# One-hot production rescheduled with a fifth slot, and the output row folded into the h2 buffer

A Trainium2 kernel in raw Bass, reviewed for correctness before it was run.

## The reference

~~~python
import numpy as np
import jax
import jax.numpy as jnp
def _softmax(x, axis=-1):
    return jax.nn.softmax(x, axis=axis)
def _gelu(x):
    return jax.nn.gelu(x, approximate=True)
def _silu(x):
    return jax.nn.silu(x)
def _sigmoid(x):
    return jax.nn.sigmoid(x)
def _layernorm(x, axis=-1, eps=1e-05):
    m = jnp.mean(x, axis=axis, keepdims=True)
    v = jnp.var(x, axis=axis, keepdims=True)
    return (x - m) / jnp.sqrt(v + eps)
def _scatter_add(tgt, idx, src, axis=0):
    return tgt.at[idx].add(src)
def _segment_sum(src, seg, n):
    return jax.ops.segment_sum(src, seg, n)
kernel_name = 'mk_dlrm_tower_d1_rec_r8_db6373'
def setup_inputs(seed: int=0):
    np.random.seed(seed)
    _w = jnp.asarray
    def _rec_inputs():
        import jax
        import jax.numpy as jnp
        _tk = jax.random.key(seed)
        dense_ctx = jax.random.normal(jax.random.fold_in(_tk, 190), (2048, 16), jnp.float32)
        ids = jnp.stack([jax.random.randint(jax.random.fold_in(_tk, 200 + f), (2048,), 0, v, jnp.int32) for f, v in enumerate([1000, 12500, 1250, 1250, 12500, 125000, 125000, 125000, 12500, 1250, 1000, 12500, 12500, 12500, 125000, 125000, 1250, 125000, 12500, 12500, 12500, 12500, 1250, 1250, 1000, 12500, 12500, 1250, 1250, 12500, 1000, 12500, 12500, 12500, 1000, 12500, 1250, 1250, 1000, 1000])], axis=1)
        tbl_0 = 0.05 * jax.random.normal(jax.random.fold_in(_tk, 500 + 0), (1000, 32), jnp.float32)
        tbl_1 = 0.05 * jax.random.normal(jax.random.fold_in(_tk, 500 + 1), (12500, 32), jnp.float32)
        tbl_2 = 0.05 * jax.random.normal(jax.random.fold_in(_tk, 500 + 2), (1250, 32), jnp.float32)
        tbl_3 = 0.05 * jax.random.normal(jax.random.fold_in(_tk, 500 + 3), (1250, 32), jnp.float32)
        tbl_4 = 0.05 * jax.random.normal(jax.random.fold_in(_tk, 500 + 4), (12500, 32), jnp.float32)
        tbl_5 = 0.05 * jax.random.normal(jax.random.fold_in(_tk, 500 + 5), (125000, 32), jnp.float32)
        tbl_6 = 0.05 * jax.random.normal(jax.random.fold_in(_tk, 500 + 6), (125000, 32), jnp.float32)
        tbl_7 = 0.05 * jax.random.normal(jax.random.fold_in(_tk, 500 + 7), (125000, 32), jnp.float32)
        tbl_8 = 0.05 * jax.random.normal(jax.random.fold_in(_tk, 500 + 8), (12500, 32), jnp.float32)
        tbl_9 = 0.05 * jax.random.normal(jax.random.fold_in(_tk, 500 + 9), (1250, 32), jnp.float32)
        tbl_10 = 0.05 * jax.random.normal(jax.random.fold_in(_tk, 500 + 10), (1000, 32), jnp.float32)
        tbl_11 = 0.05 * jax.random.normal(jax.random.fold_in(_tk, 500 + 11), (12500, 32), jnp.float32)
        tbl_12 = 0.05 * jax.random.normal(jax.random.fold_in(_tk, 500 + 12), (12500, 32), jnp.float32)
        tbl_13 = 0.05 * jax.random.normal(jax.random.fold_in(_tk, 500 + 13), (12500, 32), jnp.float32)
        tbl_14 = 0.05 * jax.random.normal(jax.random.fold_in(_tk, 500 + 14), (125000, 32), jnp.float32)
        tbl_15 = 0.05 * jax.random.normal(jax.random.fold_in(_tk, 500 + 15), (125000, 32), jnp.float32)
        tbl_16 = 0.05 * jax.random.normal(jax.random.fold_in(_tk, 500 + 16), (1250, 32), jnp.float32)
        tbl_17 = 0.05 * jax.random.normal(jax.random.fold_in(_tk, 500 + 17), (125000, 32), jnp.float32)
        tbl_18 = 0.05 * jax.random.normal(jax.random.fold_in(_tk, 500 + 18), (12500, 32), jnp.float32)
        tbl_19 = 0.05 * jax.random.normal(jax.random.fold_in(_tk, 500 + 19), (12500, 32), jnp.float32)
        tbl_20 = 0.05 * jax.random.normal(jax.random.fold_in(_tk, 500 + 20), (12500, 32), jnp.float32)
        tbl_21 = 0.05 * jax.random.normal(jax.random.fold_in(_tk, 500 + 21), (12500, 32), jnp.float32)
        tbl_22 = 0.05 * jax.random.normal(jax.random.fold_in(_tk, 500 + 22), (1250, 32), jnp.float32)
        tbl_23 = 0.05 * jax.random.normal(jax.random.fold_in(_tk, 500 + 23), (1250, 32), jnp.float32)
        tbl_24 = 0.05 * jax.random.normal(jax.random.fold_in(_tk, 500 + 24), (1000, 32), jnp.float32)
        tbl_25 = 0.05 * jax.random.normal(jax.random.fold_in(_tk, 500 + 25), (12500, 32), jnp.float32)
        tbl_26 = 0.05 * jax.random.normal(jax.random.fold_in(_tk, 500 + 26), (12500, 32), jnp.float32)
        tbl_27 = 0.05 * jax.random.normal(jax.random.fold_in(_tk, 500 + 27), (1250, 32), jnp.float32)
        tbl_28 = 0.05 * jax.random.normal(jax.random.fold_in(_tk, 500 + 28), (1250, 32), jnp.float32)
        tbl_29 = 0.05 * jax.random.normal(jax.random.fold_in(_tk, 500 + 29), (12500, 32), jnp.float32)
        tbl_30 = 0.05 * jax.random.normal(jax.random.fold_in(_tk, 500 + 30), (1000, 32), jnp.float32)
        tbl_31 = 0.05 * jax.random.normal(jax.random.fold_in(_tk, 500 + 31), (12500, 32), jnp.float32)
        tbl_32 = 0.05 * jax.random.normal(jax.random.fold_in(_tk, 500 + 32), (12500, 32), jnp.float32)
        tbl_33 = 0.05 * jax.random.normal(jax.random.fold_in(_tk, 500 + 33), (12500, 32), jnp.float32)
        tbl_34 = 0.05 * jax.random.normal(jax.random.fold_in(_tk, 500 + 34), (1000, 32), jnp.float32)
        tbl_35 = 0.05 * jax.random.normal(jax.random.fold_in(_tk, 500 + 35), (12500, 32), jnp.float32)
        tbl_36 = 0.05 * jax.random.normal(jax.random.fold_in(_tk, 500 + 36), (1250, 32), jnp.float32)
        tbl_37 = 0.05 * jax.random.normal(jax.random.fold_in(_tk, 500 + 37), (1250, 32), jnp.float32)
        tbl_38 = 0.05 * jax.random.normal(jax.random.fold_in(_tk, 500 + 38), (1000, 32), jnp.float32)
        tbl_39 = 0.05 * jax.random.normal(jax.random.fold_in(_tk, 500 + 39), (1000, 32), jnp.float32)
        _rk = jax.random.fold_in(_tk, 7)
        W_top1 = 0.0354441 * jax.random.normal(jax.random.fold_in(_tk, 801), (796, 512), jnp.float32)
        W_top2 = 0.0441942 * jax.random.normal(jax.random.fold_in(_tk, 802), (512, 256), jnp.float32)
        W_top3 = 0.0625 * jax.random.normal(jax.random.fold_in(_tk, 803), (256, 1), jnp.float32)
        b_top1 = jnp.zeros((512,), jnp.float32)
        b_top2 = jnp.zeros((256,), jnp.float32)
        return (dense_ctx, ids, tbl_0, tbl_1, tbl_2, tbl_3, tbl_4, tbl_5, tbl_6, tbl_7, tbl_8, tbl_9, tbl_10, tbl_11, tbl_12, tbl_13, tbl_14, tbl_15, tbl_16, tbl_17, tbl_18, tbl_19, tbl_20, tbl_21, tbl_22, tbl_23, tbl_24, tbl_25, tbl_26, tbl_27, tbl_28, tbl_29, tbl_30, tbl_31, tbl_32, tbl_33, tbl_34, tbl_35, tbl_36, tbl_37, tbl_38, tbl_39, W_top1, b_top1, W_top2, b_top2, W_top3)
    dense_ctx, ids, tbl_0, tbl_1, tbl_2, tbl_3, tbl_4, tbl_5, tbl_6, tbl_7, tbl_8, tbl_9, tbl_10, tbl_11, tbl_12, tbl_13, tbl_14, tbl_15, tbl_16, tbl_17, tbl_18, tbl_19, tbl_20, tbl_21, tbl_22, tbl_23, tbl_24, tbl_25, tbl_26, tbl_27, tbl_28, tbl_29, tbl_30, tbl_31, tbl_32, tbl_33, tbl_34, tbl_35, tbl_36, tbl_37, tbl_38, tbl_39, W_top1, b_top1, W_top2, b_top2, W_top3 = _rec_inputs()
    def _L0_rec_setup():
        import jax, jax.numpy as jnp
        import numpy as np
        NUM_FIELDS = 40
        EMBED_DIM = 32
        BATCH = 512
        NUM_PAIRS = NUM_FIELDS * (NUM_FIELDS - 1) // 2
        key = jax.random.key(seed)
        k1, k2 = jax.random.split(key)
        inputs = jax.random.normal(k1, (BATCH, NUM_FIELDS, EMBED_DIM), dtype=jnp.float32)
        std = (2.0 / (EMBED_DIM + EMBED_DIM)) ** 0.5
        bilinear_matrices = jax.random.normal(k2, (NUM_PAIRS, EMBED_DIM, EMBED_DIM), dtype=jnp.float32) * std
        return {'inputs': inputs, 'bilinear_matrices': bilinear_matrices}
    _L0_rec_all = _L0_rec_setup()
    _L0_rec_in = {k: v for k, v in _L0_rec_all.items() if k in ('bilinear_matrices',)}
    del _L0_rec_all
    return {'dense_ctx': dense_ctx, 'ids': ids, 'tbl_0': tbl_0, 'tbl_1': tbl_1, 'tbl_2': tbl_2, 'tbl_3': tbl_3, 'tbl_4': tbl_4, 'tbl_5': tbl_5, 'tbl_6': tbl_6, 'tbl_7': tbl_7, 'tbl_8': tbl_8, 'tbl_9': tbl_9, 'tbl_10': tbl_10, 'tbl_11': tbl_11, 'tbl_12': tbl_12, 'tbl_13': tbl_13, 'tbl_14': tbl_14, 'tbl_15': tbl_15, 'tbl_16': tbl_16, 'tbl_17': tbl_17, 'tbl_18': tbl_18, 'tbl_19': tbl_19, 'tbl_20': tbl_20, 'tbl_21': tbl_21, 'tbl_22': tbl_22, 'tbl_23': tbl_23, 'tbl_24': tbl_24, 'tbl_25': tbl_25, 'tbl_26': tbl_26, 'tbl_27': tbl_27, 'tbl_28': tbl_28, 'tbl_29': tbl_29, 'tbl_30': tbl_30, 'tbl_31': tbl_31, 'tbl_32': tbl_32, 'tbl_33': tbl_33, 'tbl_34': tbl_34, 'tbl_35': tbl_35, 'tbl_36': tbl_36, 'tbl_37': tbl_37, 'tbl_38': tbl_38, 'tbl_39': tbl_39, 'W_top1': W_top1, 'b_top1': b_top1, 'W_top2': W_top2, 'b_top2': b_top2, 'W_top3': W_top3, 'L0_rec_bilinear_matrices': _L0_rec_in['bilinear_matrices']}
def reference(dense_ctx, ids, tbl_0, tbl_1, tbl_2, tbl_3, tbl_4, tbl_5, tbl_6, tbl_7, tbl_8, tbl_9, tbl_10, tbl_11, tbl_12, tbl_13, tbl_14, tbl_15, tbl_16, tbl_17, tbl_18, tbl_19, tbl_20, tbl_21, tbl_22, tbl_23, tbl_24, tbl_25, tbl_26, tbl_27, tbl_28, tbl_29, tbl_30, tbl_31, tbl_32, tbl_33, tbl_34, tbl_35, tbl_36, tbl_37, tbl_38, tbl_39, W_top1, b_top1, W_top2, b_top2, W_top3, L0_rec_bilinear_matrices):
    import jax
    import jax.numpy as jnp
    def _L0_rec_ref(inputs, bilinear_matrices):
        import jax, jax.numpy as jnp
        import numpy as np
        NUM_FIELDS = 40
        EMBED_DIM = 32
        BATCH = 512
        NUM_PAIRS = NUM_FIELDS * (NUM_FIELDS - 1) // 2
        num_fields = inputs.shape[1]
        iidx, jidx = jnp.triu_indices(num_fields, k=1)
        xi = inputs[:, iidx, :]
        xj = inputs[:, jidx, :]
        out = jnp.einsum('bpd,pde,bpe->bp', xi, bilinear_matrices, xj)
        return out
    e = jnp.stack([tbl_0[ids[:, 0]], tbl_1[ids[:, 1]], tbl_2[ids[:, 2]], tbl_3[ids[:, 3]], tbl_4[ids[:, 4]], tbl_5[ids[:, 5]], tbl_6[ids[:, 6]], tbl_7[ids[:, 7]], tbl_8[ids[:, 8]], tbl_9[ids[:, 9]], tbl_10[ids[:, 10]], tbl_11[ids[:, 11]], tbl_12[ids[:, 12]], tbl_13[ids[:, 13]], tbl_14[ids[:, 14]], tbl_15[ids[:, 15]], tbl_16[ids[:, 16]], tbl_17[ids[:, 17]], tbl_18[ids[:, 18]], tbl_19[ids[:, 19]], tbl_20[ids[:, 20]], tbl_21[ids[:, 21]], tbl_22[ids[:, 22]], tbl_23[ids[:, 23]], tbl_24[ids[:, 24]], tbl_25[ids[:, 25]], tbl_26[ids[:, 26]], tbl_27[ids[:, 27]], tbl_28[ids[:, 28]], tbl_29[ids[:, 29]], tbl_30[ids[:, 30]], tbl_31[ids[:, 31]], tbl_32[ids[:, 32]], tbl_33[ids[:, 33]], tbl_34[ids[:, 34]], tbl_35[ids[:, 35]], tbl_36[ids[:, 36]], tbl_37[ids[:, 37]], tbl_38[ids[:, 38]], tbl_39[ids[:, 39]]], axis=1)
    z = _L0_rec_ref(e, L0_rec_bilinear_matrices)
    z = z.reshape(z.shape[0], -1)
    h = jnp.concatenate([z, dense_ctx], axis=1)
    h = jnp.maximum(h @ W_top1 + b_top1, 0.0)
    h = jnp.maximum(h @ W_top2 + b_top2, 0.0)
    y = h @ W_top3
    return y
_drawn_inputs = setup_inputs
def setup_inputs(seed=0):
    import zlib
    import numpy as np
    out = dict(_drawn_inputs(seed))
    spreads = {'b_top1': (0.0, 0.1), 'b_top2': (0.0, 0.1)}
    factors = {'tbl_0': 3.629,
     'tbl_1': 3.32,
     'tbl_2': 3.452,
     'tbl_3': 3.023,
     'tbl_4': 3.279,
     'tbl_5': 3.19,
     'tbl_6': 3.509,
     'tbl_7': 3.327,
     'tbl_8': 3.081,
     'tbl_9': 2.975,
     'tbl_10': 3.212,
     'tbl_11': 3.587,
     'tbl_12': 3.003,
     'tbl_13': 3.224,
     'tbl_14': 3.284,
     'tbl_15': 3.447,
     'tbl_16': 3.212,
     'tbl_17': 3.227,
     'tbl_18': 3.57,
     'tbl_19': 3.265,
     'tbl_20': 3.078,
     'tbl_21': 3.327,
     'tbl_22': 3.225,
     'tbl_23': 2.947,
     'tbl_24': 3.389,
     'tbl_25': 3.482,
     'tbl_26': 3.159,
     'tbl_27': 3.455,
     'tbl_28': 3.283,
     'tbl_29': 3.203,
     'tbl_30': 3.255,
     'tbl_31': 3.001,
     'tbl_32': 3.357,
     'tbl_33': 3.225,
     'tbl_34': 3.27,
     'tbl_35': 3.161,
     'tbl_36': 3.48,
     'tbl_37': 3.331,
     'tbl_38': 3.479,
     'tbl_39': 3.096}
    for name, (base, spread) in spreads.items():
        noise = np.random.default_rng([zlib.crc32(name.encode()), seed]).standard_normal(out[name].shape)
        drawn = base * np.exp(spread * noise) if base else spread * noise
        out[name] = jnp.asarray(drawn.astype(out[name].dtype))
    for name, factor in factors.items():
        out[name] = (out[name] * factor).astype(out[name].dtype)
    return out
~~~

## The kernel before

This version passed the check below.

Parts that the change does not touch are left out, as marked.

~~~python
import numpy as np
import concourse.bass as bass
import concourse.mybir as mybir
from contextlib import ExitStack
F32 = mybir.dt.float32
F16 = mybir.dt.float16
BF16 = mybir.dt.bfloat16
I32 = mybir.dt.int32
ALU = mybir.AluOpType
ACT = mybir.ActivationFunctionType
P = 128
FIELDS, DIM = 40, 32
BATCH, DENSE = 2048, 16
H1, H2 = 512, 256
CF = P // DIM
CHUNKS = FIELDS // CF
PAIRS = FIELDS * (FIELDS - 1) // 2
ROWS = [256, 512, 512, 512, 256]
OFF = [sum(ROWS[:o]) for o in range(len(ROWS))]
BLOCKS = len(ROWS)
NB = max(ROWS)
SUBS = NB // P
assert sum(ROWS) == BATCH
CHUNK_OF_STEP = [CHUNKS - 1 - c for c in range(CHUNKS)]
# ... lines 25 to 28 left out
UNITS = [u for a in CHUNK_OF_STEP for u in units_of(a)]
NU = len(UNITS)
FIRST_UNIT = {c: UNITS.index(units_of(a)[0]) for c, a in enumerate(CHUNK_OF_STEP) if units_of(a)}
UPT = 8
ZT = (NU + UPT - 1) // UPT
DENSE_SLOT = UPT - 1
# ... lines 35 to 49 left out
RUNS = slot_runs()
SLOT = {(a, J): slot + J - lo for _, a, lo, hi, slot in RUNS for J in range(lo, hi + 1)}
assert len(SLOT) == NU
CYCLES, FIRST_CYCLE = [], []
# ... lines 54 to 63 left out
G = len(CYCLES)
FIRST_CYCLE.append(G)
CYCLE_OF = {(o, k): g for g, (o, ks) in enumerate(CYCLES) for k in ks}
def pair(i, j):
    return i * (FIELDS - 1) - i * (i - 1) // 2 + (j - i - 1)
W_WIDTH = [P * len(units_of(a)) for a in CHUNK_OF_STEP]
W_START = [sum(W_WIDTH[:c]) for c in range(CHUNKS)]
W_COLS = sum(W_WIDTH)
# ... lines 72 to 76 left out
W_LOADS = [0 if a == CHUNKS - 1 else CF + (len(back_pairs(a)) if a % 2 == 0 else 0) for a in CHUNK_OF_STEP]
# ... lines 78 to 88 left out
MLP_LOADS = len(W1_LOADS) + 4
KC, KP = 10, 125
GROUPS = [[36, 37, 38, 39], [0, 2, 3], [24, 9, 22, 23], [28, 30, 27]]
LOOKED = [f for fs in GROUPS for f in fs]
VOCAB = {36: 1250, 37: 1250, 38: 1000, 39: 1000, 0: 1000, 2: 1250, 3: 1250, 24: 1000, 9: 1250, 22: 1250, 23: 1250,
         28: 1250, 30: 1000, 27: 1250}
FIRST_LOOK = [0, 0, 1, 1]
SPLIT_ORDER = [0, 1, 3, 2]
SPLIT_AT = {1: 1, 3: 4, 2: 7}
def looks_of(o, J):
    return [q for q, fs in enumerate(GROUPS) if o >= FIRST_LOOK[q] and any(f // CF == J for f in fs)]
def gathered_fields(o, a):
    return [f for f in range(CF) if not any(CF * a + f in GROUPS[q] for q in looks_of(o, a))]
GATHERED = {(o, c): gathered_fields(o, a) for o in range(BLOCKS) for c, a in enumerate(CHUNK_OF_STEP)}
def pieces(fields):
    found = []
    for f in fields:
        J, q = f // CF, f % CF
        if found and found[-1][0] == J and found[-1][2] == q and found[-1][1] != 1:
            found[-1] = (J, found[-1][1], q + 1)
        else:
            found.append((J, q, q + 1))
    return found
RINGED = CHUNK_OF_STEP[1:-1]
MLP_DEPTH = [ZT] * (H1 // P) + [H1 // P] * (H2 // P) + [H2 // P]
RESULTS = len(MLP_DEPTH)
JOBS = [("look", 0, 0)]
MISC_AT = {g: [] for g in range(-1, G)}
def depth(job):
    return KC if job[0] == "look" else MLP_DEPTH[job[2]]
def place(jobs, first, last):
    weight = {job: 3 * NB if job[0] == "look" else 4 * ROWS[job[1]] for job in jobs}
    total = sum(weight[job] * depth(job) for job in jobs)
    done, at = 0, first - 1
    for job in jobs:
        JOBS.append(job)
        at += 1
        for i in range(depth(job)):
            at = max(at, first + done * (last - first) // total)
            MISC_AT[at].append(job + (i,))
            done += weight[job]
    assert at < last
def mlp_jobs(o, js=range(RESULTS)):
    return [("mlp", o, j) for j in js]
for _job, _first, _last in ((("look", 1, 0), 0, 4), (("look", 0, 1), 4, 8), (("look", 1, 3), 8, 13),
                            (("look", 1, 2), 13, FIRST_CYCLE[1])):
    place([_job], _first, _last)
for _o in range(1, BLOCKS):
    _mlp, _next = mlp_jobs(_o - 1), _o + 1 < BLOCKS
    place(_mlp[:2] + [("look", _o, 1)] + _mlp[2:4] + [("look", _o + 1, 0)] * _next + _mlp[4:]
          + [("look", _o + 1, 3), ("look", _o + 1, 2)] * _next, FIRST_CYCLE[_o], FIRST_CYCLE[_o + 1] - 1)
for _j in range(RESULTS):
    JOBS.append(("mlp", BLOCKS - 1, _j))
JOB = {job: n for n, job in enumerate(JOBS)}
JOB_PARTS = {job: depth(job) for job in JOBS}
LOOK_ORDER = [job[1:] for job in JOBS if job[0] == "look"]
LOOK_PART = {(o, q, k): n * KC + k for n, (o, q) in enumerate(LOOK_ORDER) for k in range(KC)}
assert all(LOOK_ORDER.index((o, q)) >= 0 for q in range(len(GROUPS)) for o in range(FIRST_LOOK[q], BLOCKS))
SPLIT = {q: n for n, q in enumerate(SPLIT_ORDER)}
TURN_AT = {g: [] for g in range(-2, G)}
for _o in range(BLOCKS):
    for _c in range(CHUNKS):
        if GATHERED[(_o, _c)]:
            TURN_AT[max(-2, CYCLE_OF[(_o, FIRST_UNIT[_c])] - (3 if _o else 2))].append((_o, _c))
TURNS = [t for g in range(-2, G) for t in TURN_AT[g]]
TURN = {t: n for n, t in enumerate(TURNS)}
FIRST_TURN = [min(n for n, t in enumerate(TURNS) if t[0] == o) for o in range(BLOCKS)]
TWINS = [(o, a) for o in range(BLOCKS) for a in CHUNK_OF_STEP if a % 2 == 0]
TWIN_CYCLE = [CYCLE_OF[(o, UNITS.index((a, a)))] for o, a in TWINS]
TWIN_AT = {g: [] for g in range(-2, G)}
MIX_AT = {g: [] for g in range(-2, G)}
def turn_cycle(o, J):
    return next((g for g in TURN_AT if (o, CHUNK_OF_STEP.index(J)) in TURN_AT[g]), -2)
for _n, (_o, _a) in enumerate(TWINS):
    _mix = max(turn_cycle(_o, _a), TWIN_CYCLE[_n] - 3)
    MIX_AT[_mix].append(_n)
    TWIN_AT[min(_mix, max(turn_cycle(_o, _a + 1), TWIN_CYCLE[_n - 1] + 1 if _n else -2))].append(_n)
LEAD = 0.8
GATHER_ORDER = [[(c, f) for oo, c in TURNS if oo == o for f in GATHERED[(o, c)]] for o in range(BLOCKS)]
def due(o, c, f):
    at = o + GATHER_ORDER[o].index((c, f)) / len(GATHER_ORDER[o]) - LEAD
    b = int(at)
    return int(FIRST_CYCLE[b] + (at - b) * (FIRST_CYCLE[b + 1] - FIRST_CYCLE[b])) if at > 0 else 0
DUE = {(o, c, f): due(o, c, f) for o in range(BLOCKS) for c, f in GATHER_ORDER[o]}
assert all(at + 6 <= g or at == 0 for (o, c, f), at in DUE.items() for g in TURN_AT if (o, c) in TURN_AT[g])
BURST = 4
U_SLOTS = 3
U_USERS = []
for _g in range(-2, G):
    if 0 <= _g + 1 < G:
        U_USERS += [("half", _g + 1, 0), ("half", _g + 1, 1)]
    U_USERS += [("turn",) + t for t in TURN_AT[_g]]
U_USE = {user: n for n, user in enumerate(U_USERS)}
X_SLOTS, R_SLOTS, P_SLOTS, Z_SLOTS, ONES = 12, 7, 6, 10, 4
assert all(sum(m[0] == "look" for m in ms) < ONES for ms in MISC_AT.values())
def x_slot(o, J):
    return (o * len(RINGED) + RINGED.index(J)) % X_SLOTS
def turned_with(slot, n):
    return sum((ROWS[o] // P) * len(GATHERED[(o, c)]) for o, c in TURNS[:n + 1] if TURN[(o, c)] % R_SLOTS == slot)
def dlrm_tower(nc, dense_ctx, ids, tables, W_top1, b_top1, W_top2, b_top2, W_top3, bil, out):
    with ExitStack() as ctx:
        def sb(name, shape, dt=F32):
            return ctx.enter_context(nc.sbuf_tensor(name, shape, dt))
        def ps(name, shape):
            return ctx.enter_context(nc.psum_tensor(name, shape, F32))
        def sem(name):
            return ctx.enter_context(nc.semaphore(name))
        NL = len(LOOKED)
        idx = sb("idx", [P, BATCH // P, FIELDS], I32)
        idx_h = sb("idx_h", [P, BATCH // P, NL], F16)
        ident_h = sb("ident_h", [P, P], F16)
        idx_wide = [sb(f"idx_wide{n}", [KP, CF, NB], F16) for n in range(2)]
        row_of = sb("row_of", [P, KC])
        row_of_i = sb("row_of_i", [P, KC], I32)
        tabs = sb("tabs", [P, NL, 3, KC * DIM], BF16)
        ones = sb("ones", [KP, ONES, CF, NB], BF16)
        rows = sb("rows", [P, R_SLOTS, SUBS, CF, DIM])
        x_T = sb("x_T", [P, X_SLOTS, NB])
        x_look = sb("x_look", [P, 3, NB])
        x_twin = sb("x_twin", [P, 2, NB])
        W = sb("W", [P, W_COLS])
        prod = sb("prod", [P, P_SLOTS, 2, NB])
        z = sb("z", [P, Z_SLOTS, NB])
        W1 = sb("W1", [P, ZT, H1])
        W2 = sb("W2", [P, H1 // P, H2])
        W3 = sb("W3", [P, H2 // P])
        b1 = sb("b1", [P, H1 // P])
        b2 = sb("b2", [P, H2 // P])
        h1 = sb("h1", [P, H1 // P, NB])
        h2 = sb("h2", [P, H2 // P, NB])
        y = sb("y", [1, NB])
        prods = prod[:].rearrange("p s r n -> p (s r n)")
        spare_z = z[:, ZT:, :].rearrange("p s n -> p (s n)")
        spare_h, spare_h1, spare_W = (t[:].rearrange("p m n -> p (m n)") for t in (h2, h1, W2))
        TABS = [len(fs) * KC * DIM for fs in GROUPS]
        stage = [prods[:, 0:TABS[0]], spare_z[:, 0:TABS[1]], spare_h1[:, 0:TABS[2]], spare_W[:, 0:TABS[3]]]
        rest = [prods[:, TABS[0]:2 * TABS[0]], spare_h[:, 0:TABS[1]], spare_z[:, 0:TABS[2]], spare_h[:, 0:TABS[3]]]
        stage, rest = ([t.rearrange("p (f n) -> p f n", n=KC * DIM) for t in ts] for ts in (stage, rest))
        idx_T = h1[:].rearrange("p m n -> p (m n)")[0:NL, :].bitcast(F16)[:, 0:BATCH]
        dense = sb("dense", [P, SUBS, CF, DIM])
        ident = sb("ident", [P, P])
        select = sb("select", [P, 2 * DIM - CF])
        idx_rows = nc.dram_tensor("idx_rows", (NL, BATCH), F16).ap()
        U = ps("U", [P, 2 * U_SLOTS, NB])
        bank_z = ps("bank_z", [P, NB])
        misc = ps("misc", [P, NB])
        ids_loaded, ids_rest_loaded = sem("ids_loaded"), sem("ids_rest_loaded")
        W_zeroed, stage_zeroed, W1_zeroed = sem("W_zeroed"), sem("stage_zeroed"), sem("W1_zeroed")
        late_stage_zeroed = sem("late_stage_zeroed")
        select_zeroed, constants, rows_zeroed = sem("select_zeroed"), sem("constants"), sem("rows_zeroed")
        ident_made, row_of_made = sem("ident_made"), sem("row_of_made")
        tabs_landed = [sem(f"tabs_landed{q}") for q in range(len(GROUPS))]
        hi_split, rest_made, mid_split, mid_rest_made, low_split = (
            sem("hi_split"), sem("rest_made"), sem("mid_split"), sem("mid_rest_made"), sem("low_split"))
        idx_h_made, idx_h_rest_made, idx_T_full, idx_T_made = sem("idx_h_made"), sem("idx_h_rest_made"), sem("idx_T_full"), sem("idx_T_made")
        ident_h_made, wide_full, wide_made = sem("ident_h_made"), sem("wide_full"), sem("wide_made")
        idx_stored = sem("idx_stored")
        wide_landed = [sem(f"wide_landed{n}") for n in range(2)]
        row_of_f_made = sem("row_of_f_made")
        ones_made, ones_used = sem("ones_made"), sem("ones_used")
        gathered = [sem(f"gathered{s}") for s in range(R_SLOTS)]
        turned, turn_kept = sem("turned"), sem("turn_kept")
        twin_copied = sem("twin_copied")
        W_landed = [sem(f"W_landed{c}") for c in range(CHUNKS)]
        mlp_loaded = sem("mlp_loaded")
        U_made, multiplied, summed = sem("U_made"), sem("multiplied"), sem("summed")
        z_kept, z_read = sem("z_kept"), sem("z_read")
        mlp_full, misc_kept = sem("mlp_full"), sem("misc_kept")
        y_stored = sem("y_stored")
        dense_loaded = sem("dense_loaded")
        block = ctx.enter_context(nc.Block())
        def load_tab(queue, q, f):
            queue.dma_start(stage[q][0:VOCAB[f] // KC, GROUPS[q].index(f), :],
                            tables[f].rearrange("(p k) d -> p (k d)", k=KC)).then_inc(tabs_landed[q], 16)
        def group_cols(q):
            at = LOOKED.index(GROUPS[q][0])
            return slice(at, at + len(GROUPS[q]))
        def tab_cols(h):
            return slice(h * KC // 2 * DIM, (h + 1) * KC // 2 * DIM)
        def last_use(n):
            o, i = divmod(n, len(RINGED))
            return 2 * (CYCLE_OF[(o, UNITS.index((0, RINGED[i])))] + 1)
        def x_of(o, J):
# ... lines 272 to 274 left out
        def free_of(o, J):
            if J in RINGED:
                n = o * len(RINGED) + RINGED.index(J) - X_SLOTS
                return last_use(n) if n >= 0 else 0
            if J == 0:
# ... lines 280 to 282 left out
        def _(sp):
# ... lines 284 to 299 left out
            def load_wide(o, q):
                n = LOOK_ORDER.index((o, q))
                if n > 1:
                    sp.wait_ge(ones_made, (n - 1) * KC)
                sp.dma_start(idx_wide[n % 2][:, 0:len(GROUPS[q]), 0:ROWS[o]],
                             idx_rows[group_cols(q), OFF[o]:OFF[o] + ROWS[o]].partition_broadcast(KP)
                             ).then_inc(wide_landed[n % 2], 16)
# ... lines 307 to 313 left out
            def store_y(o):
                sp.wait_ge(misc_kept, JOB[("mlp", o, RESULTS - 1)] + 1)
                sp.dma_start(out[OFF[o]:OFF[o] + ROWS[o], :].rearrange("n o -> o n"), y[0:1, 0:ROWS[o]]
                             ).then_inc(y_stored, 16)
            load_tab(sp, 0, 36)
            load_tab(sp, 0, 37)
# ... lines 320 to 341 left out
            load_wide(1, 3)
            for t, row, at, m in W1_LOADS[:len(W1_LOADS) // 2]:
                sp.dma_start(W1[row:row + m, t, :], W_top1[at:at + m, :]).then_inc(mlp_loaded, 16)
            load_wide(1, 2)
# ... lines 346 to 348 left out
            sp.dma_start(W2[:], W_top2.rearrange("(m p) n -> p m n", p=P)).then_inc(mlp_loaded, 16)
            with nc.allow_non_contiguous_dma(reason="biases and output column, a few values"):
                sp.dma_start(W3[:], W_top3.rearrange("(m p) o -> p (m o)", p=P)).then_inc(mlp_loaded, 16)
                sp.dma_start(b1[:], b_top1.rearrange("(m p) -> p m", p=P)).then_inc(mlp_loaded, 16)
# ... lines 353 to 360 left out
            store_y(BLOCKS - 1)
            sp.wait_ge(y_stored, 16 * BLOCKS)
        @block.gpsimd
        def _(pool):
# ... lines 365 to 369 left out
            pool.wait_ge(ids_loaded, 16)
            begun = [0] * R_SLOTS
            for n, (o, c) in enumerate(TURNS):
                if n == 1:
                    pool.wait_ge(misc_kept, JOB[("look", 0, 0)] + 1)
                if n >= R_SLOTS:
                    pool.wait_ge(turned, n - R_SLOTS + 1)
                for f in GATHERED[(o, c)]:
                    field = CF * CHUNK_OF_STEP[c] + f
                    if DUE[(o, c, f)]:
                        pool.wait_ge(summed, DUE[(o, c, f)])
                    if n == FIRST_TURN[1] and f == GATHERED[(o, c)][0]:
                        pool.wait_ge(ids_rest_loaded, 16)
                        pool.wait_ge(rows_zeroed, 1)
                    for t in range(ROWS[o] // P):
                        nc.gpsimd.indirect_dma_start(
                            out=rows[:, n % R_SLOTS, t, f, :], out_offset=None, in_=tables[field][:, :],
                            in_offset=bass.IndirectOffsetOnAxis(
                                ap=idx[:, OFF[o] // P + t, field:field + 1], axis=0),
                        ).then_inc(gathered[n % R_SLOTS], 16)
                        begun[n % R_SLOTS] += 1
                        if sum(begun) % BURST == 0 and n > 0:
                            pool.wait_ge(gathered[n % R_SLOTS], 16 * begun[n % R_SLOTS])
        @block.scalar
        def _(act):
            def split_hi(q):
                fs = group_cols(q)
                act.wait_ge(tabs_landed[q], 16 * len(GROUPS[q]))
                for h in range(2):
                    nc.scalar.activation(tabs[0:KP, fs, 0, tab_cols(h)], stage[q][0:KP, :, tab_cols(h)], ACT.Copy
                                         ).then_inc(hi_split, 1)
            def split_mid(q):
                fs = group_cols(q)
                for h in range(2):
                    act.wait_ge(rest_made, 2 * SPLIT[q] + h + 1)
                    nc.scalar.activation(tabs[0:KP, fs, 1, tab_cols(h)], rest[q][0:KP, :, tab_cols(h)], ACT.Copy
                                         ).then_inc(mid_split, 1)
            def keep_z(o, t):
                act.wait_ge(summed, CYCLE_OF[(o, min(NU, t * UPT + UPT) - 1)] + 1)
                at = o * ZT + t
                if at >= Z_SLOTS:
                    earlier, part = divmod(at - Z_SLOTS, ZT)
                    if part < ZT - 1:
                        act.wait_ge(z_read, earlier * (ZT - 1) + part + 1)
                    else:
                        act.wait_ge(mlp_full, earlier * RESULTS + H1 // P)
                nc.scalar.activation(z[:, at % Z_SLOTS, 0:ROWS[o]], bank_z[:, 0:ROWS[o]], ACT.Copy
                                     ).then_inc(z_kept, 1)
            def keep_turn(o, c):
                n, N = TURN[(o, c)], ROWS[o]
                at = 2 * (U_USE[("turn", o, c)] % U_SLOTS)
                J = CHUNK_OF_STEP[c]
                if free_of(o, J):
                    act.wait_ge(multiplied, free_of(o, J))
                act.wait_ge(turned, n + 1)
                for _, lo, hi in pieces([CF * J + f for f in GATHERED[(o, c)]]):
                    last = nc.scalar.activation(x_of(o, J)[lo * DIM:hi * DIM, :], U[lo * DIM:hi * DIM, at, 0:N],
                                                ACT.Copy)
                last.then_inc(turn_kept, 1)
            def keep_look(o, q):
                act.wait_ge(ones_used, LOOK_PART[(o, q, KC - 1)] + 1)
                for J, lo, hi in pieces(GROUPS[q]):
                    if free_of(o, J):
                        act.wait_ge(multiplied, free_of(o, J))
                    last = nc.scalar.activation(x_of(o, J)[lo * DIM:hi * DIM, :], misc[lo * DIM:hi * DIM, 0:ROWS[o]],
                                                ACT.Copy)
                last.then_inc(misc_kept, 1)
            def wait_kept(o, J):
                c = CHUNK_OF_STEP.index(J)
                if GATHERED[(o, c)]:
                    act.wait_ge(turn_kept, TURN[(o, c)] + 1)
                for q in looks_of(o, J):
                    act.wait_ge(misc_kept, JOB[("look", o, q)] + 1)
            def copy_twin(n):
                (o, a), N = TWINS[n], ROWS[TWINS[n][0]]
                if n:
                    act.wait_ge(multiplied, 2 * (TWIN_CYCLE[n - 1] + 1))
                wait_kept(o, a + 1)
                for r in range(CF):
                    nc.scalar.activation(x_twin[r * DIM:(r + 1) * DIM, 1, 0:N],
                                         x_of(o, a + 1)[(CF - 1 - r) * DIM:(CF - r) * DIM, :], ACT.Copy)
                for r in range(2):
                    nc.scalar.activation(x_twin[r * DIM:(r + 1) * DIM, 0, 0:N],
                                         x_of(o, a + 1)[(CF - 1 - r) * DIM:(CF - r) * DIM, :], ACT.Copy)
            def mix_twin(n):
                (o, a), N = TWINS[n], ROWS[TWINS[n][0]]
                wait_kept(o, a)
                nc.scalar.activation(x_twin[2 * DIM:, 0, 0:N], x_of(o, a)[2 * DIM:, :], ACT.Copy
                                     ).then_inc(twin_copied, 1)
            def keep_mlp(o, j, bank):
                N = ROWS[o]
                act.wait_ge(mlp_full, o * RESULTS + j + 1)
                if j < H1 // P:
                    done = nc.scalar.activation(h1[:, j, 0:N], bank[:, 0:N], ACT.Relu, bias=b1[:, j:j + 1])
                elif j < RESULTS - 1:
                    m = j - H1 // P
                    done = nc.scalar.activation(h2[:, m, 0:N], bank[:, 0:N], ACT.Relu, bias=b2[:, m:m + 1])
                else:
                    if o:
                        act.wait_ge(y_stored, o * 16)
                    done = nc.scalar.activation(y[0:1, 0:N], bank[0:1, 0:N], ACT.Copy)
                done.then_inc(misc_kept, 1)
            act.wait_ge(wide_full, 1)
            nc.scalar.activation(idx_wide[0][:, :, 0:ROWS[0]].rearrange("p (b s) n -> p b s n", s=2),
                                 U[0:KP, 4:6, :].rearrange("p b (s n) -> p b s n", s=2), ACT.Copy
                                 ).then_inc(wide_made, 1)
            nc.scalar.activation(dense[:].rearrange("p t r d -> p t (r d)"),
                                 ident[:].unsqueeze(1).to_broadcast([P, SUBS, P]), ACT.Copy, scale=0.0)
            nc.scalar.activation(W1[:].rearrange("p t n -> p (t n)").rearrange("p (b n) -> p b n", n=P),
                                 ident[:].unsqueeze(1).to_broadcast([P, ZT * H1 // P, P]), ACT.Copy, scale=0.0
                                 ).then_inc(W1_zeroed, 1)
            split_hi(0)
            split_mid(0)
            act.wait_ge(idx_T_full, 1)
            nc.scalar.activation(idx_T, U[0:NL, 0:BATCH // NB, :].rearrange("p b n -> p (b n)"), ACT.Copy
                                 ).then_inc(idx_T_made, 1)
            act.wait_ge(idx_T_made, 1)
            act.dma_start(idx_rows[:, :], idx_T).then_inc(idx_stored, 16)
            keep_look(0, 0)
            for g in range(-2, G + 1):
                for q, at in SPLIT_AT.items():
                    if g == at - 1:
                        split_hi(q)
                    if g == at + 1:
                        split_mid(q)
                if g >= 1:
                    o, ks = CYCLES[g - 1]
                    if ks[-1] % UPT == UPT - 1 or ks[-1] == NU - 1:
                        keep_z(o, ks[-1] // UPT)
                if g == G:
                    break
                for kind, o, j, i in MISC_AT.get(g, []):
                    if i == JOB_PARTS[(kind, o, j)] - 1:
                        if kind == "look":
                            keep_look(o, j)
                        else:
# ... lines 506 to 518 left out
        def _(dve):
# ... lines 520 to 544 left out
            def split_low(q):
                fs = group_cols(q)
                for h in range(2):
                    dve.wait_ge(mid_split, 2 * SPLIT[q] + h + 1)
                    nc.vector.tensor_tensor(tabs[0:KP, fs, 2, tab_cols(h)], rest[q][0:KP, :, tab_cols(h)],
                                            tabs[0:KP, fs, 1, tab_cols(h)], ALU.subtract).then_inc(low_split, 1)
            def one_hot(o, q, k):
                N, fs = ROWS[o], GROUPS[q]
                n, job = LOOK_PART[(o, q, k)], LOOK_ORDER.index((o, q))
                if k == 0:
                    if job == 0:
                        dve.wait_ge(wide_made, 1)
                    else:
                        dve.wait_ge(wide_landed[job % 2], 16 * ((job + 1) // 2))
                if n >= ONES:
                    dve.wait_ge(ones_used, n - ONES + 1)
                nc.vector.tensor_scalar(ones[:, n % ONES, 0:len(fs), 0:N], idx_wide[job % 2][:, 0:len(fs), 0:N],
                                        row_of[0:KP, k:k + 1], None, ALU.is_equal).then_inc(ones_made, 1)
            def multiply(g, h):
                o, ks = CYCLES[g]
                N = ROWS[o]
                at = 2 * (U_USE[("half", g, h)] % U_SLOTS)
                to = prod[:, (2 * g + h) % P_SLOTS]
                if 2 * g + h >= P_SLOTS:
                    dve.wait_ge(summed, (2 * g + h - P_SLOTS) // 2 + 1)
                dve.wait_ge(U_made, 2 * g + h + 1)
                Js = [UNITS[k][1] for k in ks]
                m = 0
                while m < len(ks):
                    n = 1
                    if UNITS[ks[m]][0] == Js[m]:
# ... lines 576 to 585 left out
                    else:
                        while (m + n < len(ks) and UNITS[ks[m + n]][0] != Js[m + n]
                               and Js[m] in RINGED and Js[m + n] in RINGED
                               and x_slot(o, Js[m + n]) == x_slot(o, Js[m]) + n):
                            n += 1
                        if n > 1:
# ... lines 592 to 594 left out
                        last = nc.vector.tensor_tensor(
                            to[:, :, m * N:(m + n) * N].rearrange("p r (m n) -> p r m n", m=n),
                            U[:, at:at + 2, m * N:(m + n) * N].rearrange("p r (m n) -> p r m n", m=n),
                            xs.unsqueeze(1).to_broadcast([P, 2, n, N]), ALU.mult)
                    m += n
                last.then_inc(multiplied, 1)
            dve.wait_ge(row_of_f_made, 1)
            for k in range(ONES):
                one_hot(0, 0, k)
            split_rest(0)
            dve.wait_ge(ids_rest_loaded, 16)
            to_half(ROWS[0] // P, BATCH // P, beside[:1])
            to_half(0, BATCH // P, beside[1:]).then_inc(idx_h_rest_made, 1)
            split_low(0)
            for k in range(ONES, KC):
                one_hot(0, 0, k)
            nc.vector.memset(select[:], 0.0).then_inc(select_zeroed, 1)
            nc.vector.memset(rows[:].rearrange("p r s f d -> p r (s f d)")[:, :, ROWS[0] // P * P:], 0.0
                             ).then_inc(rows_zeroed, 1)
            dve.wait_ge(select_zeroed, 1)
            for s in range(CF):
                at = CF * (UPT - 1) + s
                last = nc.vector.memset(select[s * DIM:(s + 1) * DIM, at:at + 1], 1.0)
            last.then_inc(constants, 1)
            for g in range(-1, G):
                if g >= 0:
                    multiply(g, 0)
                    multiply(g, 1)
                for q, at in SPLIT_AT.items():
                    if g == at:
                        split_rest(q)
                    if g == at + 1:
                        split_low(q)
                for kind, o, q, k in MISC_AT.get(g + 1, []):
                    if kind == "look":
                        one_hot(o, q, k)
        @block.tensor
        def _(pe):
            def look(o, q, k):
                N, fs = ROWS[o], GROUPS[q]
                n, job = LOOK_PART[(o, q, k)], JOB[("look", o, q)]
                if k == 0 and job:
                    pe.wait_ge(misc_kept, job)
                if o == FIRST_LOOK[q] and k % (KC // 2) == 0:
                    pe.wait_ge(low_split, 2 * SPLIT[q] + k // (KC // 2) + 1)
                pe.wait_ge(ones_made, n + 1)
                for part in range(3):
                    for s, field in enumerate(fs):
                        f = field % CF
                        last = nc.tensor.matmul(misc[f * DIM:(f + 1) * DIM, 0:N],
                                                tabs[0:KP, LOOKED.index(field), part, k * DIM:(k + 1) * DIM],
                                                ones[:, n % ONES, s, 0:N],
                                                start=(k == 0 and part == 0), stop=(k == KC - 1 and part == 2),
                                                skip_group_check=True)
                last.then_inc(ones_used, 1)
            def wait_U(user):
                n = U_USE[user]
                if n >= U_SLOTS:
                    prior = U_USERS[n - U_SLOTS]
                    if prior[0] == "half":
                        pe.wait_ge(multiplied, 2 * prior[1] + prior[2] + 1)
                    else:
                        pe.wait_ge(turn_kept, TURN[prior[1:]] + 1)
                return 2 * (n % U_SLOTS)
            def turn(o, c):
                n = TURN[(o, c)]
                at = wait_U(("turn", o, c))
                pe.wait_ge(gathered[n % R_SLOTS], 16 * turned_with(n % R_SLOTS, n))
                for t in range(ROWS[o] // P):
                    last = nc.tensor.transpose(U[:, at, t * P:(t + 1) * P],
                                               rows[:, n % R_SLOTS, t].rearrange("p f d -> p (f d)"), ident[:])
                last.then_inc(turned, 1)
            def project(g):
# ... lines 668 to 670 left out
                if ks[0] == FIRST_UNIT[c]:
                    if GATHERED[(o, c)]:
                        pe.wait_ge(turn_kept, TURN[(o, c)] + 1)
                    for J in [a, CHUNKS - 1] if c == 1 else [a]:
                        for q in looks_of(o, J):
                            pe.wait_ge(misc_kept, JOB[("look", o, q)] + 1)
                    if o == 0:
                        pe.wait_ge(W_landed[c], 16 * W_LOADS[c])
                for h in range(2):
                    at = wait_U(("half", g, h))
                    for m, k in enumerate(ks):
                        at_W = w_col(a, UNITS[k][1])
                        if h == 0 and UNITS[k] == (a, a):
                            pe.wait_ge(twin_copied, TWINS.index((o, a)) + 1)
                        for r in (2 * h, 2 * h + 1):
                            row = slice(r * DIM, (r + 1) * DIM)
                            if UNITS[k] != (a, a):
                                last = nc.tensor.matmul(U[:, at + r % 2, m * N:(m + 1) * N], W[row, at_W:at_W + P],
                                                        x_of(o, a)[row, :], start=True, stop=True,
                                                        skip_group_check=True)
                                continue
                            for side in range(2):
                                own = side == 0 and r == 0 or side == 1 and r < CF - 1
                                x = x_of(o, a)[row, :] if own else x_twin[row, 1, 0:N]
                                last = nc.tensor.matmul(U[side * P // 2:(side + 1) * P // 2, at + r % 2,
                                                          m * N:(m + 1) * N],
                                                        W[row, at_W + side * P // 2:at_W + (side + 1) * P // 2], x,
                                                        start=True, stop=True, skip_group_check=True)
                    last.then_inc(U_made, 1)
            def sum_up(g):
                o, ks = CYCLES[g]
                N, t = ROWS[o], ks[0] // UPT
                if ks[0] % UPT == 0 and g:
                    pe.wait_ge(z_kept, o * ZT + t)
                pe.wait_ge(multiplied, 2 * g + 2)
                for m, k in enumerate(ks):
                    slot = SLOT[UNITS[k]]
                    sel = select[:, CF * (UPT - 1 - slot):CF * (UPT - 1 - slot) + DIM]
                    for r in range(CF):
                        last = nc.tensor.matmul(bank_z[r * DIM:(r + 1) * DIM, 0:N], sel,
                                                prod[:, (2 * g + r // 2) % P_SLOTS, r % 2, m * N:(m + 1) * N],
                                                start=(k == t * UPT), stop=(k % UPT == UPT - 1),
                                                skip_group_check=True)
                if ks[-1] == NU - 1:
                    pe.wait_ge(dense_loaded, 16 * sum(ROWS[:o + 1]) // P)
                    for h in range(N // P):
                        for r in range(CF):
                            last = nc.tensor.matmul(bank_z[r * DIM:(r + 1) * DIM, h * P:(h + 1) * P],
                                                    dense[:, h, r, :], ident[:], start=False, stop=True,
                                                    skip_group_check=True)
                last.then_inc(summed, 1)
            def mlp(o, j, t, bank):
                N, depth = ROWS[o], MLP_DEPTH[j]
                if o == 0 and j == 0 and t == 0:
                    pe.wait_ge(mlp_loaded, 16 * MLP_LOADS)
                if j == 0:
                    pe.wait_ge(z_kept, o * ZT + t + 1)
                if j < H1 // P:
                    lhs, rhs = W1[:, t, j * P:(j + 1) * P], z[:, (o * ZT + t) % Z_SLOTS, 0:N]
                elif j < RESULTS - 1:
                    lhs, rhs = W2[:, t, (j - H1 // P) * P:(j - H1 // P + 1) * P], h1[:, t, 0:N]
                else:
                    lhs, rhs = W3[:, t:t + 1], h2[:, t, 0:N]
                res = bank[:, 0:N] if j < RESULTS - 1 else bank[0:1, 0:N]
                last = nc.tensor.matmul(res, lhs, rhs, start=(t == 0), stop=(t == depth - 1), skip_group_check=True)
                if t == depth - 1:
                    last.then_inc(mlp_full, 1)
# ... lines 738 to 757 left out
            for g in range(-2, G):
# ... lines 759 to 762 left out
                for kind, o, j, i in MISC_AT.get(g, []):
                    if kind == "look":
                        look(o, j, i)
                    else:
                        if i == 0:
                            pe.wait_ge(misc_kept, JOB[(kind, o, j)])
                        mlp(o, j, i, misc)
                for o, c in TURN_AT[g]:
# ... lines 771 to 788 left out
def kernel(**inputs):
# ... lines 790 to 793 left out
    for name, value in inputs.items():
        a = np.ascontiguousarray(value)
        arrays["in_" + name] = a
        args[name] = nc.dram_tensor("in_" + name, a.shape, mybir.dt.from_np(a.dtype), kind="ExternalInput").ap()
    out = nc.dram_tensor("out_y", (BATCH, 1), F32, kind="ExternalOutput").ap()
# ... lines 799 to 803 left out
~~~

## The change

The DVE used to build all one-hot tiles for cycle g+1 at the end of cycle g, so cycles with several table look-ups were heavy. The change plans the tiles backwards from their use, about one per cycle, with a fifth `ones` slot so that they can run further ahead. To pay for that slot in SBUF, the separate `y` row is dropped and the result is written over row 0 of `h2`, with the `y_stored` wait moved ahead of the first write to that part of `h2`.

~~~diff
--- before.py
+++ after.py
@@ -178,10 +178,24 @@
     if 0 <= _g + 1 < G:
         U_USERS += [("half", _g + 1, 0), ("half", _g + 1, 1)]
     U_USERS += [("turn",) + t for t in TURN_AT[_g]]
 U_USE = {user: n for n, user in enumerate(U_USERS)}
-X_SLOTS, R_SLOTS, P_SLOTS, Z_SLOTS, ONES = 12, 7, 6, 10, 4
+X_SLOTS, R_SLOTS, P_SLOTS, Z_SLOTS, ONES = 12, 7, 6, 10, 5
 assert all(sum(m[0] == "look" for m in ms) < ONES for ms in MISC_AT.values())
+HOT_USE = {LOOK_PART[m[1:]]: g for g, ms in MISC_AT.items() for m in ms if m[0] == "look"}
+HOT_AT = {g: [] for g in range(-2, G)}
+HOTS_AT_ONCE = 1
+def spread_hots():
+    at = G
+    for n in sorted(HOT_USE, reverse=True):
+        freed = HOT_USE.get(n - ONES, -3) + 1
+        at = min(at, HOT_USE[n] - 1)
+        while at > freed and len(HOT_AT[at]) >= HOTS_AT_ONCE:
+            at -= 1
+        assert freed <= at
+        HOT_AT[at].insert(0, n)
+spread_hots()
+LOOK_OF_PART = {n: part for part, n in LOOK_PART.items()}
 def x_slot(o, J):
     return (o * len(RINGED) + RINGED.index(J)) % X_SLOTS
 def turned_with(slot, n):
     return sum((ROWS[o] // P) * len(GATHERED[(o, c)]) for o, c in TURNS[:n + 1] if TURN[(o, c)] % R_SLOTS == slot)
@@ -215,17 +229,17 @@
         b1 = sb("b1", [P, H1 // P])
         b2 = sb("b2", [P, H2 // P])
         h1 = sb("h1", [P, H1 // P, NB])
         h2 = sb("h2", [P, H2 // P, NB])
-        y = sb("y", [1, NB])
         prods = prod[:].rearrange("p s r n -> p (s r n)")
         spare_z = z[:, ZT:, :].rearrange("p s n -> p (s n)")
         spare_h, spare_h1, spare_W = (t[:].rearrange("p m n -> p (m n)") for t in (h2, h1, W2))
         TABS = [len(fs) * KC * DIM for fs in GROUPS]
         stage = [prods[:, 0:TABS[0]], spare_z[:, 0:TABS[1]], spare_h1[:, 0:TABS[2]], spare_W[:, 0:TABS[3]]]
         rest = [prods[:, TABS[0]:2 * TABS[0]], spare_h[:, 0:TABS[1]], spare_z[:, 0:TABS[2]], spare_h[:, 0:TABS[3]]]
         stage, rest = ([t.rearrange("p (f n) -> p f n", n=KC * DIM) for t in ts] for ts in (stage, rest))
         idx_T = h1[:].rearrange("p m n -> p (m n)")[0:NL, :].bitcast(F16)[:, 0:BATCH]
+        y = h2[0:1, 0, :]
         dense = sb("dense", [P, SUBS, CF, DIM])
         ident = sb("ident", [P, P])
         select = sb("select", [P, 2 * DIM - CF])
         idx_rows = nc.dram_tensor("idx_rows", (NL, BATCH), F16).ap()
@@ -462,12 +476,12 @@
                 if j < H1 // P:
                     done = nc.scalar.activation(h1[:, j, 0:N], bank[:, 0:N], ACT.Relu, bias=b1[:, j:j + 1])
                 elif j < RESULTS - 1:
                     m = j - H1 // P
+                    if m == 0 and o:
+                        act.wait_ge(y_stored, o * 16)
                     done = nc.scalar.activation(h2[:, m, 0:N], bank[:, 0:N], ACT.Relu, bias=b2[:, m:m + 1])
                 else:
-                    if o:
-                        act.wait_ge(y_stored, o * 16)
                     done = nc.scalar.activation(y[0:1, 0:N], bank[0:1, 0:N], ACT.Copy)
                 done.then_inc(misc_kept, 1)
             act.wait_ge(wide_full, 1)
             nc.scalar.activation(idx_wide[0][:, :, 0:ROWS[0]].rearrange("p (b s) n -> p b s n", s=2),
@@ -624,11 +638,10 @@
                     if g == at:
                         split_rest(q)
                     if g == at + 1:
                         split_low(q)
-                for kind, o, q, k in MISC_AT.get(g + 1, []):
-                    if kind == "look":
-                        one_hot(o, q, k)
+                for n in HOT_AT[g]:
+                    one_hot(*LOOK_OF_PART[n])
         @block.tensor
         def _(pe):
             def look(o, q, k):
                 N, fs = ROWS[o], GROUPS[q]
~~~

## The check

The check is the build for the chip, then a run in the instruction-level simulator with its race detector on. The run must end, and the outputs must be finite and agree with the reference within bounds. The ways it can end:

A. it passes
B. a data race: two accesses to the same memory (SBUF, PSUM or DRAM) that nothing orders, a PSUM bank conflict among them
C. a semaphore race: a wait that different increments can meet, or an increment or clear that is not ordered with a wait and can change what the wait sees
D. deadlock or hang: instructions wait on each other for ever, whether the build finds the cycle, the simulator stops, or the run times out
E. NaN or inf turns up in an output or on the way
F. wrong values: finite, but they differ from the reference by more than the check allows
G. a read of memory that was never written or still holds another tile's data, or an access out of bounds
H. the build refuses the kernel: no space, an operand or instruction that the hardware rules do not allow, or a check of the builder such as low-precision accumulation
I. the chip stops the program with an error

## The review, before the run

**Riskiest: where `spread_hots` puts the first tiles, and whether the DVE emits them.**

The first planned job, `("look", 1, 0)`, is placed over cycles 0 to 4. Its parts are n = 10..19, with uses at 0,0,0,1,1,2,2,2,3,3. Job 0 is not in `MISC_AT`, so for n = 10..14 `HOT_USE.get(n - ONES, -3) + 1` gives freed = -2.

Walking backwards:
- n = 15, 16 and 17 have freed = 1 and land at 1.
- n = 14 lands at 0.
- n = 13 finds cycle 0 full and lands at -1.
- n = 12 starts at -1, finds it full, and since -1 > -2 moves to -2.
- n = 11 and n = 10 follow to -2.

So `HOT_AT[-2] = [10, 11, 12]`, and `assert freed <= at` is satisfied. The DVE loop is still `for g in range(-1, G)`, so `HOT_AT[-2]` is never read. Three one-hots are never issued, including k = 0 of look (1, 0). PE and ACT start at -2; the DVE does not.

Consequences, in order:
1. The wait `dve.wait_ge(wide_landed[job % 2], ...)` sits under `if k == 0`. For job 1 it disappears with n = 10. The first emitted tile of that job is n = 13 (k = 3) in cycle -1. It reads `idx_wide[1]` after waiting only for `ones_used >= 9`. Only `wide_landed[1]` announces the DMA that fills `idx_wide[1]`, and in the code shown the DVE next waits on it at job 3. In the code shown, for n = 13 at least: Nothing orders the DMA write before the reads by n = 13..19, even if the data happens to have landed.
2. `ones_made` then runs three behind its numbering. `look(1, 0, 0)` waits for 11 and is released by tile 13. It reads slot 10 % 5 = 0, which holds tile 5 of look (0, 0). That tile wrote columns 0:256 only, while this look reads 0:512, so half the operand was never written.
3. Part n now needs tile n+3. Part 39 (use 12) needs tile 42, planned for DVE cycle 14. `multiply(14)` needs `project(14)`, which by the order of `U_USERS` belongs to PE cycle 13, so the engines would stop. The totals cannot match either: 177 increments against a last wait of 180.

The unordered read comes first in program and in time. The unwritten read and the hang lie behind it.

**Slots elsewhere.** Every later n has `HOT_USE[n] - HOT_USE[n-5] >= 2` (n = 15: 2-0, n = 95: 87-85, n = 177: 185-183), so the asserts hold. `ones_used >= n - ONES + 1` protects slot reuse with five slots. The start-up loops `range(ONES)` and `range(ONES, KC)` follow the constant.

**Tiles moved earlier against SP order.** The first tile of (2, 3) moves from cycle 58 to 55, while `mlp(0, 6)` stays at 58. If the omitted SP lines issue `store_y(0)` before `load_wide(2, 3)`, that would block. The source shown cannot settle this, but time order favours the load first.

**`y` on `h2[0:1, 0, :]`.** The last layer's matmuls read `h2`, and the second one increments `mlp_full`. ACT waits for that before writing `y`, so the overwrite follows the reads. The store waits for `misc_kept`. The next block's m = 0 write waits for `y_stored >= o * 16`, matching one store per block. Column block 1 does not overlap. Safe.

**`h2` as split staging.** `rest[1]` and `rest[3]` are finished by about cycle 5, long before block 0's MLP starts at 25. Safe.

**Space.** The fifth slot adds 4096 bytes per partition and `y` gives back 2048. The total is about 212.3 thousand bytes against about 208 KiB usable (by the Trainium skill's SBUF page). Tight, but it fits.

**Numerics, PSUM banks.** The arithmetic and bank assignment are unchanged.

**Least trust:** `HOT_AT[-2]` against `range(-1, G)`, and the `wide_landed` wait lost with it.

Chances: A 3%, B 54%, C 1%, D 15%, E 11%, F 2%, G 12%, H 2%, I 0%.

Forecast: B

## The result

The version read memory that it had not written, or went out of bounds.

~~~text
RuntimeError: Attempt to read data for sbuf tensor idx_wide1 (id: 10) accessed memory that's uninitialized
~~~

## The repair

A later version passed the same check. Against the failing version:

~~~diff
--- before.py
+++ after.py
@@ -176,24 +176,24 @@
 U_USERS = []
 for _g in range(-2, G):
     if 0 <= _g + 1 < G:
         U_USERS += [("half", _g + 1, 0), ("half", _g + 1, 1)]
     U_USERS += [("turn",) + t for t in TURN_AT[_g]]
 U_USE = {user: n for n, user in enumerate(U_USERS)}
 X_SLOTS, R_SLOTS, P_SLOTS, Z_SLOTS, ONES = 12, 7, 6, 10, 5
 assert all(sum(m[0] == "look" for m in ms) < ONES for ms in MISC_AT.values())
 HOT_USE = {LOOK_PART[m[1:]]: g for g, ms in MISC_AT.items() for m in ms if m[0] == "look"}
-HOT_AT = {g: [] for g in range(-2, G)}
+HOT_AT = {g: [] for g in range(-1, G)}
 HOTS_AT_ONCE = 1
 def spread_hots():
     at = G
     for n in sorted(HOT_USE, reverse=True):
-        freed = HOT_USE.get(n - ONES, -3) + 1
+        freed = HOT_USE.get(n - ONES, -1 - 1) + 1
         at = min(at, HOT_USE[n] - 1)
         while at > freed and len(HOT_AT[at]) >= HOTS_AT_ONCE:
             at -= 1
         assert freed <= at
         HOT_AT[at].insert(0, n)
 spread_hots()
 LOOK_OF_PART = {n: part for part, n in LOOK_PART.items()}
 def x_slot(o, J):
     return (o * len(RINGED) + RINGED.index(J)) % X_SLOTS
~~~

## Which parts matter

Each of these was run through the same check:

- only the part of the repair at lines 190 to 190 (from `freed = HOT_USE.get(n - ONES, -3) + 1`) of the failing version: passed the check

## Why

**The cause.** A bound that the change adds and one that the code already had do not agree. `HOT_AT = {g: [] for g in range(-2, G)}` and `freed = HOT_USE.get(n - ONES, -3) + 1` let the planner place a tile in cycle -2. The DVE issues tiles in `for n in HOT_AT[g]:` inside `for g in range(-1, G):`, so whatever is planned for -2 is never issued.

**The arithmetic.** Job 0, `("look", 0, 0)`, takes parts 0 to 9 and is not in `MISC_AT`. The next job, `("look", 1, 0)`, takes parts 10 to 19. `place` spreads it over cycles 0 to 4, with uses 0, 0, 0, 1, 1, 2, 2, 2, 3, 3.

For n = 10 to 14, `n - ONES` is 5 to 9. Those keys are missing, so the default gives freed = -2. The backward walk then goes as follows:
- n = 15, 16 and 17 sit at cycle 1, where freed = 1.
- n = 14 takes cycle 0.
- n = 13 finds cycle 0 full and takes -1.
- n = 12 finds -1 full and steps to -2.
- n = 11 and n = 10 follow through `min`.

`assert freed <= at` holds, because it compares with the planner's own lower bound and not with the loop's.

**The message.** `one_hot` waits on `wide_landed` only under `if k == 0:`. For job 1 that is n = 10, which was dropped. The first tile of the job that is issued is n = 13, with k = 3, in DVE trip g = -1. It waits only for `ones_used` to reach 9 and then reads `idx_wide[job % 2]`, which is `idx_wide[1]`.

In the code shown, nothing but `load_wide` writes that buffer; ACT fills only `idx_wide[0]`. The DVE read it before the DMA had landed, and the simulator stopped with `sbuf tensor idx_wide1 (id: 10) accessed memory that's uninitialized`.

The message names no instruction. However, every tile of job 1 reads the same region, four fields by 512 columns, and job 1's load fills the whole of it. A first failure there points to the first tile, n = 13.

**The repair.** The changed default alone passed. With `-1 - 1`, freed for n = 10 to 14 becomes -1. Parts 12, 11 and 10 then stop at -1 beside 13, so `HOT_AT[-1]` is [10, 11, 12, 13], and trip -1 issues all four. The k = 0 wait is back ahead of every read of job 1.

The `ones_made` numbering is right again as well: 180 increments, against 10 + 167 = 177 before. This is a cure and does not merely silence the check.

The other edit, `range(-1, G)` in `HOT_AT`, was not needed. With the new default nothing reaches -2, so the extra key stays empty. By the code, that edit alone would make the insert at -2 fail with a missing key while the plan is built (not run).

**Not settled.** The run stopped at the read of `idx_wide1`. Whether the race detector would have reported the pair, had the data landed in time, is not shown. Neither are the later effects of the missing tiles: a look reading a `ones` slot whose tile was never issued, and the waits on `ones_made` that come up three short.

## On a chip

Yes. The DVE would read `idx_wide[1]` with no wait on the DMA that fills it, and by the Trainium skill's DMA page the data is known to have landed only at the full count of the completion semaphore, so stale indices are possible. By the code, the three missing `ones_made` increments would also leave PE waiting for a count that never comes; neither was run on a chip.

## The review in hindsight

The review found the cause: `HOT_AT[-2]` is filled and never read, parts 10 to 12 vanish, and the `wide_landed` wait goes with the k = 0 tile. It named n = 13 as the first unprotected read of `idx_wide[1]`. It still forecast B, while the result was G.

The sentence "Nothing orders the DMA write before the reads by n = 13..19, even if the data happens to have landed." is true of n = 13, the first of those reads. The step that went wrong is what followed from it: the review took the event to be a race report and did not ask what the bytes hold when the data has not landed. The shown code answers: ACT's start-up copy fills only `idx_wide[0]`, so job 1's load is the first write to `idx_wide[1]`. A read that comes too early therefore meets memory never written, which the simulator refuses on the spot.

The review then put its unwritten read on the `ones` slot and called it "behind it". The same DVE read was already one. G deserved at least as much weight as B.

## What to carry to other kernels

When a plan made ahead of time is consumed by a loop, compare the lowest and highest key the planner can fill with the loop's range; an assert against the planner's own bound does not show that every entry is issued. When a wait hangs on the first item of a group, a dropped first item takes the wait away from the rest of the group, and a first item moved behind others takes it away from those. When an unordered read meets the first write a buffer ever gets, expect an uninitialised-read error as readily as a race report.
